# A change to a kernel

A Trainium2 kernel in Tile for eight cores. Each change is traced through the code before it is run; then its result is given, and at the end why.

## The kernel

This version passes the check below. Parts that the changes do not touch are left out, as marked.

~~~python
import concourse.bass as bass
from concourse import mybir
from concourse.libnrt import PhysicalAddress, get_dma_mask_from_physical, logical_to_physical_core_id
from contextlib import ExitStack
BF = mybir.dt.bfloat16
F32 = mybir.dt.float32
AF = mybir.ActivationFunctionType
ALU = mybir.AluOpType
AX = mybir.AxisListType
N = 2708
D = 512
NC = 8
RQ = 340
RS = 352
NT = 22
QT = [(0, 0, 128), (1, 128, 128), (2, 256, 84)]
WQKV = ["L0_gnn_Wks", "L0_gnn_Wqs", "L0_gnn_Wvs"]
RG = [list(range(NC))]
EPS = 1e-5
M0, M1, M2 = list(range(0, 8)), list(range(8, 16)), list(range(16, 22))
GROUPS = {
    128: [[0, 1, 2, 3], [4, 5, 6, 7], [8, 9, 10, 11], [12, 13, 14, 15], [16, 17, 18, 19], [20, 21]],
    84: [list(range(0, 6)), list(range(6, 12)), list(range(12, 18)), list(range(18, 22))],
}
def input_shard_spec():
    return {}
class K:
    pass
def after(g, dma, name):
    g.tc.add_manual_dep(dma.ins, name, mybir.DependencyInfo(mybir.DependencyClass.Sync, mybir.DependencyReason.DATA))
def load_first(g):
    nc, ins, cst = g.nc, g.ins, g.cst
# ... lines 33 to 36 left out
    g.x = cst.tile([128, 3, D], BF, name="x_own")
    g.wqkv = g.big.tile([128, 3, 8, 4, 64], BF, name="wqkv", tag="pT")
# ... lines 39 to 42 left out
    g.adj = g.big.tile([128, 3, NC, RS], BF, name="adj_own", tag="rows", bufs=2)
# ... lines 44 to 48 left out
def load_w(g, i, key, h0, h1, eng=None):
    return (eng or g.nc.sync).dma_start(out=g.wqkv[:, i, h0:h1].rearrange("p h k c -> p h (k c)"), in_=g.ins[key][h0:h1].rearrange("h (p k) c -> p h (k c)", k=4))
def load_adj(g, t):
    nc, adj = g.nc, g.ins["adj"]
    qt, q0, sz = QT[t]
    return (nc.sync.dma_start(out=g.adj[0:sz, qt, 0:7, 0:RQ], in_=adj[bass.ds(g.start + q0, sz), 0:7 * RQ].rearrange("q (r c) -> q r c", c=RQ)),
            nc.sync.dma_start(out=g.adj[0:sz, qt, 7, 12:RQ], in_=adj[bass.ds(g.start + q0, sz), 7 * RQ:N]))
def load_second(g, name):
    ds = [load_w(g, 2, WQKV[2], 2, 8), *load_adj(g, 1), *load_adj(g, 2),
          load_w(g, 0, "L0_gnn_Wks", 4, 8), load_w(g, 1, "L0_gnn_Wqs", 4, 8)]
    for d in ds:
        after(g, d, name)
def load_third(g, name):
    nc, ins, cst = g.nc, g.ins, g.cst
    def w512(key, tag, bufs=1, src=None):
        t = cst.tile([128, 4, D], BF, name="w_" + key, tag=tag, bufs=bufs)
        src = ins[key] if src is None else src
        after(g, nc.sync.dma_start(out=t[:], in_=src.rearrange("(k p) o -> p k o", p=128)), name)
        return t
    g.wo = w512("wo", "wo", src=ins["L0_gnn_Wo"].rearrange("h k o -> (h k) o"))
    g.w1 = w512("L1_gnn_W", "wraw", 2)
    g.w3 = w512("L3_gnn_W", "wraw", 2)
    g.e = w512("L2_gnn_edge_w", "w_e")
    g.load_w2 = lambda: w512("L2_gnn_weight", "wraw", 2)
    def row(key, src):
        t = cst.tile([128, D], BF, name=key)
        after(g, nc.sync.dma_start(out=t[:], in_=src.to_broadcast([128, D])), name)
        return t
    g.b1 = row("b1", ins["L1_gnn_b"][:].unsqueeze(0))
    g.b3 = row("b3", ins["L3_gnn_b"][:].unsqueeze(0))
    g.b2 = row("b2", ins["L2_gnn_bias"][:].unsqueeze(0))
    g.nw = row("nw", ins["L2_gnn_node_w"].rearrange("d o -> o d"))
def load_diagonal(g):
    g.diag = g.work.tile([128, 6, 128], BF, name="diag", tag="adj_rem", bufs=2)
    for qt, q0, sz in QT:
        g.nc.sync.dma_start(out=g.diag[0:sz, qt, 0:sz], in_=g.ins["adj"][bass.ds(g.start + q0, sz), bass.ds(g.start + q0, sz)])
def constants(g):
    nc, cst = g.nc, g.cst
    nc.scalar.preload_act_table_set("natural_log_exp_and_others")
    g.idf = cst.tile([128, 128], F32, name="idf")
    nc.gpsimd.memset(g.idf[:], 0.0)
    nc.gpsimd.affine_select(out=g.idf[:], in_=g.idf[:], compare_op=ALU.not_equal, fill=1.0, base=0, pattern=[[-1, 128]], channel_multiplier=1)
    g.idb = cst.tile([128, 128], BF, name="idb")
    nc.vector.tensor_copy(out=g.idb[:], in_=g.idf[:])
    g.eps = cst.tile([128, 1], F32, name="eps")
    nc.gpsimd.memset(g.eps[:], EPS)
    g.ones_f = cst.tile([128, 128], F32, name="ones_f")
    nc.gpsimd.memset(g.ones_f[:], 1.0)
    g.ones_b = cst.tile([128, 128], BF, name="ones_b")
    nc.gpsimd.memset(g.ones_b[:], 1.0)
    g.rden = cst.tile([128, 3, 8], F32, name="rden")
    nc.gpsimd.memset(g.rden[:], 1.0)
    g.dinv = cst.tile([128, 3], F32, name="dinv")
    nc.gpsimd.memset(g.dinv[:], 1.0)
def psum_b(g, dt=F32):
    n = 512 if dt == F32 else 1024
    if g.ps2 is None:
        return g.psb.tile([128, n], dt, name="pB", tag="B")
    return g.ps2.tile([128, n], dt, name="pW", tag="W", bufs=2)
def psum_c(g, dt=F32):
    return g.ps2.tile([128, 512 if dt == F32 else 1024], dt, name="pC", tag="C", bufs=6)
def psum_a(g, dt=F32):
    return g.psa.tile([128, 2, 512 if dt == F32 else 1024], dt, name="pA", tag="A")
def psum_1(g, dt=F32):
    g.turn1 = (g.turn1 + 1) % 5
    if g.turn1 < 3:
        return psum_a(g, dt)[:, 0]
    return g.psb.tile([128, 512 if dt == F32 else 1024], dt, name="pB", tag="BO"[g.turn1 - 3])
def pack_shared(eng, rem, t):
    eng(out=rem.rearrange("p a (r b) -> p a r b", b=16), in_=t[:, :, 256:RS].rearrange("p r (a b) -> p a r b", b=16))
def adj_pack(g, t):
    qt, q0, sz = QT[t]
    rem = g.work.tile([128, 6, 128], BF, name="adj_rem", tag="adj_rem", bufs=2)
    pack_shared(g.nc.vector.tensor_copy, rem[0:sz], g.adj[0:sz, qt])
    return rem
def adj_transpose(g, t, rem, mts, ps, copies):
    nc = g.nc
    qt, q0, sz = QT[t]
    for i, mt in enumerate(mts):
        src = g.adj[0:sz, qt, mt % 8, (mt // 8) * 128:(mt // 8) * 128 + 128] if mt < 16 else rem[0:sz, mt - 16, :]
        nc.tensor.transpose(ps[:, i, 0:sz], src, g.idb[0:sz, 0:sz])
    n = len(mts) // len(copies)
    for c, eng in enumerate(copies):
        eng(out=g.adjT[:, mts[0] + c * n:mts[0] + c * n + n, q0:q0 + sz], in_=ps[:, c * n:c * n + n, 0:sz])
def sum_tile(g, part, mT, t, m0=0, m1=NT):
    qt, q0, sz = QT[t]
    with g.nc.allow_low_precision("sums of bf16 terms are made in fp32 and rounded once"):
        g.nc.vector.tensor_reduce(out=part[:, q0:q0 + sz], in_=mT[:, m0:m1, q0:q0 + sz].rearrange("p m q -> p q m"), axis=AX.X, op=ALU.add)
def sum_rows(g, out, part, more=None):
    nc = g.nc
    ps = psum_c(g)
    for t, (qt, q0, sz) in enumerate(QT):
        nc.tensor.matmul(ps[0:sz, qt:qt + 1], lhsT=part[:, q0:q0 + sz], rhs=g.ones_b[:, 0:1], start=True, stop=(more is None or t == 2), skip_group_check=True)
        if more is not None and t < 2:
            nc.tensor.matmul(ps[0:sz, qt:qt + 1], lhsT=more[:, q0:q0 + sz], rhs=g.ones_b[:, 0:1], start=False, stop=True, skip_group_check=True)
    for sz, a, b in ((128, 0, 2), (84, 2, 3)):
        nc.vector.tensor_copy(out=out[0:sz, a:b], in_=ps[0:sz, a:b])
def root_degrees(g):
    nc, cst = g.nc, g.cst
    g.degeps = cst.tile([128, 3], F32, name="degeps")
    g.droot = cst.tile([128, 3], F32, name="droot")
    nc.gpsimd.tensor_scalar(out=g.degeps[:], in0=g.dinv[:], scalar1=EPS, scalar2=None, op0=ALU.mult)
    nc.scalar.activation(out=g.droot[:], in_=g.dinv[:], func=AF.Ln)
    nc.scalar.activation(out=g.dinv[:], in_=g.droot[:], func=AF.Exp, scale=-0.5)
    nc.scalar.activation(out=g.droot[:], in_=g.droot[:], func=AF.Exp, scale=0.5)
def root_diagonals(g):
    nc = g.nc
    d = g.work.tile([128, 6, 128], BF, name="droot_diag", tag="adj_rem", bufs=2)
    g.ddiag = d
    f = g.ys.tile([128, D], F32, name="droot_full", tag="y")[:, 0:128]
    nc.gpsimd.tensor_scalar(out=f, in0=g.idf[:], scalar1=g.droot[:, 2:3], scalar2=None, op0=ALU.mult)
    nc.gpsimd.tensor_copy(out=d[:, 0], in_=f)
    nc.gpsimd.tensor_tensor(out=d[:, 1], in0=f, in1=d[:, 0], op=ALU.subtract)
def add_identity(g, op):
    nc = g.nc
    for t in range(2):
        own = g.adjT[:, bass.ds(g.pid_v + 8 * t, 1), 128 * t:128 * t + 128]
        nc.vector.tensor_tensor(out=own, in0=own, in1=g.idb[:].unsqueeze(1), op=op)
def transpose_weight(g, w, wt, k, ps=None, eng=None):
    nc = g.nc
    ps = psum_b(g, BF) if ps is None else ps
    for ot in range(4):
        nc.tensor.transpose(ps[:, ot * 128:ot * 128 + 128], w[:, ot, k * 128:k * 128 + 128], g.idb[:])
    (eng or nc.vector.tensor_copy)(out=wt[:, k, :], in_=ps[:, 0:512])
def edge_norm(g):
    nc, cst = g.nc, g.cst
    sq = g.work.tile([128, 6, 128], BF, name="edge_sq", tag="k_rem", bufs=2)
    rows = cst.tile([128, 4], F32, name="edge_rows")
    g.negc = cst.tile([128, 1], F32, name="negc")
    for k in range(4):
        nc.scalar.activation(out=sq[:, 0:4, :].rearrange("p a b -> p (a b)"), in_=g.e[:, k, :], func=AF.Square, accum_out=rows[:, k:k + 1])
    ps = psum_c(g)
    nc.tensor.matmul(ps[:, 0:4], lhsT=g.ones_f[:], rhs=rows[:], start=True, stop=True)
    nc.vector.tensor_reduce(out=g.negc[:], in_=ps[:, 0:4], axis=AX.X, op=ALU.add)
    nc.vector.tensor_scalar(out=g.negc[:], in0=g.negc[:], scalar1=-1.0, scalar2=None, op0=ALU.mult)
def fast_ok(g):
    nc = g.nc
    w = g.work.tile([128, 2 * RS], F32, name="ok_work", tag="k_own")
# ... lines 187 to 193 left out
    for qt, q0, sz in QT:
        nc.vector.scalar_tensor_tensor(out=junk[0:sz, 0:sz], in0=g.diag[0:sz, qt, 0:sz], scalar=1.0, in1=g.idb[0:sz, 0:sz], op0=ALU.mult, op1=ALU.mult, accum_out=v[0:sz, 27 + qt:28 + qt])
    nc.vector.tensor_tensor(out=lo, in0=v, in1=lo, op=ALU.is_ge)
    nc.vector.tensor_tensor(out=hi, in0=v, in1=hi, op=ALU.is_le)
    nc.vector.tensor_tensor(out=lo, in0=lo, in1=hi, op=ALU.mult)
    nc.vector.tensor_reduce(out=ok, in_=lo, axis=AX.X, op=ALU.min)
    return ok
def count_bad(g):
    nc = g.nc
    ps = psum_b(g)
    nc.tensor.matmul(ps[0:1, 0:NC], lhsT=g.ones_f[:, 0:1], rhs=g.okall[:, :, 0], start=True, stop=True)
    n = g.small.tile([1, 1], F32, name="n_ok", tag="n_ok", bufs=1)
    nc.vector.tensor_reduce(out=n[:], in_=ps[0:1, 0:NC], axis=AX.X, op=ALU.add)
    g.flag = g.cst.tile([1, 1], mybir.dt.int32, name="flag")
    nc.vector.tensor_scalar(out=g.flag[:], in0=n[:], scalar1=128.0 * NC - 0.5, scalar2=None, op0=ALU.is_lt)
def ln_moments(g, y, sz):
    nc, small = g.nc, g.small
    st = small.tile([128, 6], F32, name="bn", tag="bn")
    mv = small.tile([128, 2], F32, name="mv", tag="mv")
    nc.vector.bn_stats(out=st[0:sz], in_=y[0:sz, :])
    nc.vector.bn_aggr(out=mv[0:sz], in_=st[0:sz])
    return mv
def ln_scale(g, mv, sz, eps=None):
    nc = g.nc
    eps = g.eps[0:sz] if eps is None else eps
    rs = g.small.tile([128, 1], F32, name="rs", tag="rs")
    nc.scalar.activation(out=rs[0:sz], in_=mv[0:sz, 1:2], func=AF.Ln, bias=eps)
    nc.scalar.activation(out=rs[0:sz], in_=rs[0:sz], func=AF.Exp, scale=-0.5)
    return rs
def ln_stats(g, y, sz):
    mv = ln_moments(g, y, sz)
    return mv, ln_scale(g, mv, sz)
def normal(eng, out, y, mv, rs, sz):
    eng.tensor_scalar(out=out, in0=y[0:sz, :], scalar1=mv[0:sz, 0:1], scalar2=rs[0:sz], op0=ALU.subtract, op1=ALU.mult)
def normal_act(g, out, y, mv, rs, sz):
    nc = g.nc
    nm = g.small.tile([128, 1], F32, name="nm", tag="nm")
    nc.vector.scalar_tensor_tensor(out=nm[0:sz], in0=mv[0:sz, 0:1], scalar=-1.0, in1=rs[0:sz], op0=ALU.mult, op1=ALU.mult)
    nc.scalar.activation(out=out, in_=y[0:sz, :], func=AF.Identity, scale=rs[0:sz], bias=nm[0:sz])
def send_row_tile(cc, sems, dst, src, t):
    if t == 2:
        cc.remote_dma_broadcast_einops(dst[:, 16:22, :], src[0:96, 2, :], remote_sem=sems[3], repeat="R (a b) f -> S (R b) a f", sizes={"a": 6, "b": 16})
        cc.wait_inc(sems[3], 16, acquire=[dst[:, 16:22, :]])
    elif t == 1:
        cc.remote_dma_broadcast_einops(dst[:, 8:16, :], src[:, 1, :], remote_sem=sems[2], repeat="R p f -> S p R f")
        cc.wait_inc(sems[2], 16, acquire=[dst[:, 8:16, :]])
    else:
        for h in range(2):
            cc.remote_dma_broadcast_einops(dst[:, 0:8, 256 * h:256 * h + 256], src[:, 0, 256 * h:256 * h + 256], remote_sem=sems[h], repeat="R p f -> S p R f")
            cc.wait_inc(sems[h], 16, acquire=[dst[:, 0:8, 256 * h:256 * h + 256]])
def row_tile(g, name, tag):
    t = g.rows.tile([128, 3, D], BF, name=name, tag=tag)
    g.nc.gpsimd.memset(t[64:96, 2, :], 0.0)
    return t
def attention(g):
    nc, tc, cst, work = g.nc, g.tc, g.cst, g.work
    wk, wq, wv = g.wqkv[:, 0], g.wqkv[:, 1], g.wqkv[:, 2]
    xT = work.tile([128, 4, RQ], BF, name="xT", tag="xT")
# ... lines 252 to 257 left out
    kown = work.tile([128, 4, RS], BF, name="k_own", tag="k_own")
    nc.gpsimd.memset(kown[:, :, RQ:RS], 0.0)
    q = work.tile([128, 4, RQ], BF, name="q_own", tag="q_own")
    vown = work.tile([128, 4, 2, 130], BF, name="v_own", tag="vown")
    vsh = work.tile([128, 4, 130], BF, name="v_shared", tag="vsh")
# ... lines 263 to 265 left out
    kall = [g.kh.tile([128, NC, RS], BF, name="k_all%d" % j, tag="kh%d" % j) for j in range(4)]
    vbuf = g.big.tile([128, NT * 520], BF, name="v_all", tag="rows", bufs=2)
# ... lines 268 to 271 left out
    def proj_qk(j, w, ps):
        for k in range(4):
            for h in range(2):
                nc.tensor.matmul(ps[64 * h:64 * h + 64, 0:RQ], lhsT=w[:, 2 * j + h, k, :], rhs=xT[:, k, :], start=(k == 0), stop=(k == 3))
    def proj_v(t, j0, j1, ps, eng):
        qt, q0, sz = QT[t]
        n = (j1 - j0) * 128
        for k in range(4):
            nc.tensor.matmul(ps[0:sz, 0:n], lhsT=xT[:, k, q0:q0 + sz], rhs=wv[:, 2 * j0:2 * j1, k, :], start=(k == 0), stop=(k == 3))
        dst = vsh[0:sz, j0:j1] if qt == 2 else vown[:, j0:j1, qt, :]
        return eng(out=dst.rearrange("p j (h c) -> p j h c", c=65)[:, :, :, 0:64], in_=ps[0:sz, 0:n].rearrange("p (j h c) -> p j h c", h=2, c=64))
    col = ExitStack()
    cc = col.enter_context(tc.collective(replica_groups=RG, shared_outs=[k[:] for k in kall] + [vbuf[:]], sems=11))
    def send_k(j):
        cc.remote_dma_broadcast_einops(kall[j][:], kown[:, j, :], remote_sem=cc.sems[j], repeat="R p f -> S p R f")
        cc.wait_inc(cc.sems[j], 16, acquire=[kall[j][:]])
    def send_v(j):
        cc.remote_dma_broadcast_einops(vall[:, j], vown[:, j], remote_sem=cc.sems[4 + j], repeat="R p t f -> S p R t f")
        cc.wait_inc(cc.sems[4 + j], 16, acquire=[vall[:, j]])
    def send_vsh(dst, src, sem):
        cc.remote_dma_broadcast_einops(dst, src, remote_sem=sem, repeat="R (a b) f -> S (R b) a f", sizes={"a": 6, "b": 16})
        cc.wait_inc(sem, 16, acquire=[dst])
    def pack_k(j):
        krem[j] = work.tile([128, 6, 128], BF, name="k_rem", tag="k_rem", bufs=2)
        pack_shared(nc.gpsimd.tensor_copy, krem[j][:], kall[j])
    ps = psum_1(g)
    proj_qk(0, wk, ps)
    nc.scalar.copy(out=kown[:, 0, 0:RQ], in_=ps[:, 0:RQ])
    send_k(0)
    ps = psum_1(g)
    proj_qk(0, wq, ps)
    nc.vector.tensor_copy(out=q[:, 0, :], in_=ps[:, 0:RQ])
    for t in range(3):
        ev = proj_v(t, 0, 1, psum_1(g), nc.vector.tensor_copy if t == 1 else nc.scalar.copy)
    send_v(0)
    send_vsh(vallsh0, vsh[0:96, 0, :], cc.sems[8])
    load_second(g, ev.ins.name)
    g.adjT = cst.tile([128, NT, RQ], BF, name="adjT")
    rem = adj_pack(g, 0)
    for mts, engs in ((M0, [nc.scalar.copy, nc.vector.tensor_copy]), (M1, [nc.scalar.copy, nc.vector.tensor_copy]), (M2, [nc.vector.tensor_copy])):
        adj_transpose(g, 0, rem, mts, psum_1(g, BF).rearrange("p (i c) -> p i c", c=128), engs)
    oT = work.tile([128, 4, RQ], BF, name="oT", tag="oT")
    order = [(j, t) for j in (0, 1) for t in range(3)] + [(j, t) for t in range(3) for j in (2, 3)]
    steps = [(j, t, gi) for j, t in order for gi in range(len(GROUPS[QT[t][2]]))]
    pt = {}
    ocur = {}
    def scores(j, t, gi):
        qt, q0, sz = QT[t]
        mts = GROUPS[sz][gi]
        s = psum_a(g)
        for i, mt in enumerate(mts):
            kc = kall[j][:, mt % 8, (mt // 8) * 128:(mt // 8) * 128 + 128] if mt < 16 else krem[j][:, mt - 16, :]
            for h in range(2):
                nc.tensor.matmul(s[:, h, i * sz:i * sz + sz], lhsT=kc[64 * h:64 * h + 64], rhs=q[64 * h:64 * h + 64, j, q0:q0 + sz], start=True, stop=True)
        n = len(mts)
        p = g.pp.tile([128, 2, 512], BF, name="p", tag="p")
        nc.scalar.activation(out=p[:, :, 0:n * sz], in_=s[:, :, 0:n * sz], func=AF.Exp, scale=0.125)
        pt[j, t, gi] = p
    def mask(j, t, gi, eng=None):
        qt, q0, sz = QT[t]
        mts = GROUPS[sz][gi]
        n = len(mts)
        eng = nc.vector if eng is None else eng
        pv = pt[j, t, gi][:, :, 0:n * sz].rearrange("p h (i q) -> p h i q", q=sz)
        eng.tensor_tensor(out=pv, in0=pv, in1=g.adjT[:, mts[0]:mts[0] + n, q0:q0 + sz].unsqueeze(1).to_broadcast([128, 2, n, sz]), op=ALU.mult)
    def values(j, mt, h):
        if mt < 16:
            return vall[:, j, mt % 8, mt // 8, 65 * h:65 * h + 65]
        if j == 0:
            return vallsh0[:, mt - 16, 65 * h:65 * h + 65]
        return vallsh[:, mt - 16, (2 * j - 2 + h) * 65:(2 * j - 2 + h) * 65 + 65]
    def av(d, j, t, gi):
        qt, q0, sz = QT[t]
        gs = GROUPS[sz]
        if gi == 0:
            ocur[0] = psum_a(g)[:, 0] if (j, t) == (3, 2) else g.psb.tile([128, 512], F32, name="o", tag="O")
        o = ocur[0]
        p = pt.pop((j, t, gi))
        for i, mt in enumerate(gs[gi]):
            for h in range(2):
                nc.tensor.matmul(o[0:sz, 65 * h:65 * h + 65], lhsT=p[:, h, i * sz:i * sz + sz], rhs=values(j, mt, h), start=(mt == 0 and h == 0), stop=(mt == NT - 1 and h == 1), skip_group_check=True)
        if gi == len(gs) - 1:
            normalise(d, j, t, o)
    pre, post, ons = [], [], []
    def normalise(d, j, t, o):
        qt, q0, sz = QT[t]
        ov = work.tile([128, 2, 65], F32, name="o_sb", tag="o_sb", bufs=2)
        rc = g.rden[:, qt, 2 * j:2 * j + 2]
        on = work.tile([128, 2, 64], BF, name="on", tag="on", bufs=4)
        nc.vector.tensor_copy(out=ov[0:sz].rearrange("p h c -> p (h c)"), in_=o[0:sz, 0:130])
        nc.vector.reciprocal(out=rc[0:sz], in_=ov[0:sz, :, 64])
        nc.vector.tensor_tensor(out=on[0:sz], in0=ov[0:sz, :, 0:64], in1=rc[0:sz].unsqueeze(2).to_broadcast([sz, 2, 64]), op=ALU.mult)
        ons.append((t, on))
        if j < 2 and t < 2 or j == 2:
            return
        done = list(ons)
        ons.clear()
        def finish():
            ps = psum_b(g, BF)
            for i, (u, tile) in enumerate(done):
                _, u0, us = QT[u]
                c0 = u0 if j < 2 else 128 * i
                nc.tensor.transpose(ps[:, c0:c0 + us], tile[0:us].rearrange("p h c -> p (h c)"), g.idb[0:us, 0:us])
            if j < 2:
                nc.vector.tensor_copy(out=oT[:, j, :], in_=ps[:, 0:RQ])
            else:
                nc.vector.tensor_copy(out=oT[:, 2:4, q0:q0 + sz], in_=ps[:, 0:256].rearrange("p (j c) -> p j c", c=128)[:, :, 0:sz])
        if j < 3:
            pre.append((d + 2, finish))
        else:
            post.append((d + 1, finish))
        if j == 3:
            st = {}
            def project():
                ps = psum_b(g)
                for i in range(4):
                    nc.tensor.matmul(ps[0:sz, :], lhsT=oT[:, i, q0:q0 + sz], rhs=g.wo[:, i, :], start=(i == 0), stop=(i == 3))
                y = g.ys.tile([128, D], F32, name="y", tag="y")
                nc.vector.tensor_tensor(out=y[0:sz, :], in0=ps[0:sz, :], in1=g.x[0:sz, qt, :], op=ALU.add)
                st["y"] = y
                st["mv"] = ln_moments(g, y, sz)
            def scale():
                st["rs"] = ln_scale(g, st["mv"], sz)
            def send():
                normal(nc.vector, g.x1b[0:sz, qt, :], st["y"], st["mv"], st["rs"], sz)
                send_row_tile(g.cc1, g.cc1.sems, g.x1all, g.x1b, t)
                if t < 2:
                    normal(nc.gpsimd, g.x1f[0:sz, qt, :], st["y"], st["mv"], st["rs"], sz)
                else:
                    normal_act(g, g.x1f[0:sz, qt, :], st["y"], st["mv"], st["rs"], sz)
            pre.append((d + 2, project))
            post.extend([(d + 2, scale), (d + 3, send)])
    def run_k(j):
        ps = psum_b(g)
        proj_qk(j, wk, ps)
        nc.vector.tensor_copy(out=kown[:, j, 0:RQ], in_=ps[:, 0:RQ])
    def run_q(j):
        ps = psum_b(g)
        proj_qk(j, wq, ps)
        nc.vector.tensor_copy(out=q[:, j, :], in_=ps[:, 0:RQ])
    def degree(t):
        qt, q0, sz = QT[t]
        if t == 0:
            g.degs = work.tile([128, 3, RS], BF, name="degrees", tag="k_own")
        a = g.adj[0:sz, qt]
        for n in (4, 2):
            nc.gpsimd.tensor_tensor(out=a[:, 0:n], in0=a[:, 0:n], in1=a[:, n:2 * n], op=ALU.add)
        nc.gpsimd.tensor_tensor(out=g.degs[0:sz, qt], in0=a[:, 0], in1=a[:, 1], op=ALU.add)
    rems = {}
    def run_adj(t, mts):
        if mts[0] == 0:
            rems[t] = adj_pack(g, t)
        ps = psum_b(g, BF)[:].rearrange("p (i c) -> p i c", c=128)
        adj_transpose(g, t, rems[t], mts, ps, [nc.vector.tensor_copy])
    def run_v(t, j0, j1):
        return proj_v(t, j0, j1, psum_b(g), nc.vector.tensor_copy)
    def run_v1():
        ps = psum_b(g)
        for t, (qt, q0, sz) in enumerate(QT):
            for k in range(4):
                nc.tensor.matmul(ps[0:sz, 128 * t:128 * t + 128], lhsT=xT[:, k, q0:q0 + sz], rhs=wv[:, 2:4, k, :], start=(k == 0), stop=(k == 3), skip_group_check=True)
        ev = nc.vector.tensor_copy(out=vown[:, 1].rearrange("p t (h c) -> p t h c", c=65)[:, :, :, 0:64], in_=ps[:, 0:256].rearrange("p (t h c) -> p t h c", h=2, c=64))
        nc.vector.tensor_copy(out=vsh[0:84, 1].rearrange("p (h c) -> p h c", c=65)[:, :, 0:64], in_=ps[0:84, 256:384].rearrange("p (h c) -> p h c", c=64))
        send_v(1)
        send_vsh_pairs(1, 2, cc.sems[9])
        return ev
    def send_vsh_pairs(j0, j1, sem):
        send_vsh(vallsh[:, :, 130 * j0 - 130:130 * j1 - 130], vsh[0:96, j0:j1, :].rearrange("p j c -> p (j c)"), sem)
    def open_x1():
        col.close()
        g.x1f = g.rows.tile([128, 3, D], F32, name="x1f", tag="xf")
        g.x1b = row_tile(g, "x1b", "xb")
        g.x1all = g.big.tile([128, NT, D], BF, name="x1_all", tag="rows", bufs=2)
        g.col1 = ExitStack()
        g.cc1 = g.col1.enter_context(tc.collective(replica_groups=RG, shared_outs=[g.x1all[:]], sems=4))
    g.w1T = cst.tile([128, 4, D], BF, name="w1T")
    g.w3T = cst.tile([128, 4, D], BF, name="w3T")
    jobs = {
        0: [lambda: run_k(1), lambda: send_k(1)], 1: [lambda: run_q(1)], 2: [lambda: load_third(g, run_v1().ins.name)],
        3: [lambda: run_adj(1, M0)], 4: [lambda: run_adj(1, M1)], 5: [lambda: run_adj(1, M2)],
        6: [lambda: run_adj(2, M0)], 7: [lambda: run_adj(2, M1)], 8: [lambda: run_adj(2, M2), lambda: pack_k(1)],
        9: [lambda: run_k(2), lambda: send_k(2)], 10: [lambda: run_q(2), lambda: load_diagonal(g)],
        11: [lambda: run_k(3), lambda: send_k(3)], 12: [lambda: run_q(3)],
        13: [lambda: run_v(0, 2, 4), lambda: degree(0)], 14: [lambda: run_v(1, 2, 4), lambda: send_v(2), lambda: send_v(3)],
        15: [lambda: run_v(2, 2, 4), lambda: send_vsh_pairs(2, 4, cc.sems[10]), lambda: pack_k(2), lambda: degree(1)],
        16: [lambda: pack_k(3), lambda: degree(2), open_x1],
        17: [lambda: nc.gpsimd.tensor_scalar(out=g.b1[:], in0=g.b1[:], scalar1=1.0 / 128, scalar2=None, op0=ALU.mult)],
    }
    more = [lambda k=k: transpose_weight(g, g.w1, g.w1T, k) for k in range(4)]
    for d, job in zip((17, 18, 19, 21), more):
        jobs.setdefault(d, []).append(job)
    pack_k(0)
    nav, masked = 0, set()
    for n in range(0, len(steps) + 6, 2):
        d = n // 2
        if n < len(steps):
            scores(*steps[n])
            scores(*steps[n + 1])
        while pre and pre[0][0] <= d:
            pre.pop(0)[1]()
        lag = 6
        while nav < min(n + 2 - lag, len(steps)):
            av(d, *steps[nav])
            nav += 1
        for job in jobs.get(d, ()):
            job()
        while post and post[0][0] <= d:
            post.pop(0)[1]()
        for i in range(n - 2, n if n + 2 < len(steps) else n + 2):
            if 0 <= i < len(steps) and steps[i] not in masked:
                masked.add(steps[i])
                mask(*steps[i], nc.gpsimd if i in (5, 9, 12, 15) else None)
    return [p[2] for p in sorted([(d, 0, f) for d, f in pre] + [(d, 1, f) for d, f in post], key=lambda p: p[0:2])]
class Aggregate:
    def __init__(self, g, rows, rhs, own=None):
        self.g, self.rows, self.rhs, self.own = g, rows, rhs, own
        self.acc = [psum_c(g) for _ in range(4)]
        self.out = g.work.tile([128, 4, RQ], BF, name="aggT", tag="aggT")
    def first(self, hooks={}, c0=0, c1=RQ, part=(0, 1, 2, 3)):
        nc = self.g.nc
        for f in part:
            for mt in range(8):
                for hook in hooks.get(8 * f + mt, ()):
                    hook()
                nc.tensor.matmul(self.acc[f][:, c0:c1], lhsT=self.rows[:, mt, f * 128:f * 128 + 128], rhs=self.rhs[:, mt, c0:c1],
                                 start=(mt == 0 and c0 == 0), stop=False, skip_group_check=True)
    def second(self, t, hooks={}):
        nc = self.g.nc
        qt, q0, sz = QT[t]
        for f in range(4):
            for mt in range(8, 16):
                for hook in hooks.get(8 * f + mt - 8, ()):
                    hook()
                nc.tensor.matmul(self.acc[f][:, q0:q0 + sz], lhsT=self.rows[:, mt, f * 128:f * 128 + 128], rhs=self.rhs[:, mt, q0:q0 + sz],
                                 start=False, stop=False, skip_group_check=True)
    def tail(self, t, part=(0, 1, 2, 3)):
        nc = self.g.nc
        qt, q0, sz = QT[t]
        for f in part:
            a = self.acc[f][:, q0:q0 + sz]
            if self.own is not None and t == 2:
                nc.tensor.matmul(a, lhsT=self.own[0:sz, qt, f * 128:f * 128 + 128], rhs=self.g.idb[0:sz, 0:sz], start=False, stop=False, skip_group_check=True)
            for mt in range(16, 22):
                nc.tensor.matmul(a, lhsT=self.rows[:, mt, f * 128:f * 128 + 128], rhs=self.rhs[:, mt, q0:q0 + sz],
                                 start=False, stop=(mt == 21 and t == 2), skip_group_check=True)
            nc.scalar.copy(out=self.out[:, f, q0:q0 + sz], in_=a)
    def start_linear(self, bias):
        ps = psum_b(self.g)
        self.g.nc.tensor.matmul(ps[:], lhsT=self.g.ones_b[:], rhs=bias[:], start=True, stop=False, skip_group_check=True)
        return ps
    def linear(self, t, w, ps=None):
        g, nc = self.g, self.g.nc
        qt, q0, sz = QT[t]
        first = ps is None
        ps = psum_b(g) if first else ps
        for k in range(4):
            nc.tensor.matmul(ps[0:sz, :], lhsT=self.out[:, k, q0:q0 + sz], rhs=w[:, k, :], start=(k == 0 and first), stop=(k == 3), skip_group_check=not first)
        return ps
class Edges:
    def __init__(self, g):
        self.g = g
        self.pT = g.big.tile([128, NT, RQ], BF, name="pT", tag="pT")
    def scores(self, mts, q0, qn):
        g, nc = self.g, self.g.nc
        s = psum_c(g)
        n = len(mts)
        for i, mt in enumerate(mts):
            for k in range(4):
                lhs = g.h[mt // 8][:, mt % 8, k, :] if mt < 16 else self.rem[:, k, mt - 16, :]
                nc.tensor.matmul(s[:, i * qn:i * qn + qn], lhsT=lhs, rhs=g.hq[:, k, q0:q0 + qn], start=(k == 0), stop=(k == 3), skip_group_check=True)
        sl = self.pT[:, mts[0]:mts[0] + n, q0:q0 + qn]
        nc.scalar.activation(out=sl, in_=s[:, 0:n * qn].rearrange("p (i q) -> p i q", q=qn), func=AF.Exp, bias=g.negc[:])
        nc.vector.tensor_tensor(out=sl, in0=sl, in1=g.adjT[:, mts[0]:mts[0] + n, q0:q0 + qn], op=ALU.mult)
    def early(self, i):
        if not self.g.safe:
            self.scores(list(range(4 * (i % 2), 4 * (i % 2) + 4)), 128 * (i // 2), 128)
    def rest(self, sm):
        g, nc = self.g, self.g.nc
        self.rem = g.kh.tile([128, 4, 6, 128], BF, name="h_rem", tag="kh3")
        self.part = g.ys.tile([128, 2 * D], BF, name="row_part", tag="y")
        self.more = g.ys.tile([128, 2 * D], BF, name="row_more", tag="y")
        for t, q0 in ((0, 0), (1, 128)):
            self.scores([8, 9, 10, 11], q0, 128)
            self.scores([12, 13, 14, 15], q0, 128)
            if t == 0:
                for k in range(4):
                    nc.vector.tensor_copy(out=self.rem[:, k].rearrange("p a (r b) -> p a r b", b=16), in_=g.h[2][:, :, k, :].rearrange("p r (a b) -> p a r b", b=16))
            sum_tile(g, self.part, self.pT, t, 0, 16)
        next(sm)
        for m0, m1 in ((0, 6), (6, 12), (12, 18), (18, 22)):
            self.scores(list(range(m0, m1)), 256, 84)
        sum_tile(g, self.part, self.pT, 2)
        for t, q0 in ((0, 0), (1, 128)):
            self.scores([16, 17, 18, 19], q0, 128)
            self.scores([20, 21], q0, 128)
            sum_tile(g, self.more, self.pT, t, 16, 22)
def layer1(g, hooks):
    nc, tc, work = g.nc, g.tc, g.work
    ag = Aggregate(g, g.x1all, g.adjT)
    g.x2f = g.rows.tile([128, 3, D], F32, name="x2f", tag="xf")
    g.x2b = row_tile(g, "x2b", "xb")
    g.x2all = g.big.tile([128, NT, D], BF, name="x2_all", tag="rows", bufs=2)
    g.h = [g.kh.tile([128, NC, 4, 128 if t < 2 else 96], BF, name="h_all%d" % t, tag="kh%d" % t) for t in range(3)]
    hown = work.tile([128, 2, 4, 128], BF, name="h_own", tag="vown")
    hownr = work.tile([128, 4, 96], BF, name="h_own_r", tag="vsh")
    nc.gpsimd.memset(hownr[:, :, 84:96], 0.0)
    g.hq = work.tile([128, 4, RQ], BF, name="hq", tag="xT")
    g.z = work.tile([128, 3], F32, name="z")
    g.zall = work.tile([128, NC, 3], F32, name="z_all")
    nc.gpsimd.memset(g.z[:], -1e30)
    x2T = {}
    ln = {}
    def moments(t, ps):
        qt, q0, sz = QT[t]
        y = g.ys.tile([128, D], F32, name="y", tag="y")
        nc.vector.scalar_tensor_tensor(out=y[0:sz, :], in0=ps[0:sz, :], scalar=0.0, in1=g.x1f[0:sz, qt, :], op0=ALU.max, op1=ALU.add)
        mv = ln_moments(g, y, sz)
        ln[t] = y, mv, ln_scale(g, mv, sz)
    def norm(t):
        qt, q0, sz = QT[t]
        normal(nc.vector, g.x2b[0:sz, qt, :], *ln[t], sz)
        normal(nc.gpsimd, g.x2f[0:sz, qt, :], *ln[t], sz)
    def transpose(t):
        qt, q0, sz = QT[t]
        pt = psum_b(g, BF)
        for k in range(4):
            nc.tensor.transpose(pt[:, k * 128:k * 128 + sz], g.x2b[0:sz, qt, k * 128:k * 128 + 128], g.idb[0:sz, 0:sz])
        x2T[t] = work.tile([128, 4, 128], BF, name="x2T", tag="x2T", bufs=2)
        nc.scalar.copy(out=x2T[t][:, :, 0:sz], in_=pt[:, 0:512].rearrange("p (k c) -> p k c", c=128)[:, :, 0:sz])
    def edge(t):
        qt, q0, sz = QT[t]
        ps = psum_b(g)
        for d in range(4):
            for k in range(4):
                nc.tensor.matmul(ps[:, d * 128:d * 128 + sz], lhsT=g.e[:, k, d * 128:d * 128 + 128], rhs=x2T[t][:, k, 0:sz], start=(k == 0), stop=(k == 3), skip_group_check=True)
        src = ps[:].rearrange("p (k c) -> p k c", c=128)[:, :, 0:sz]
        if t == 2:
            nc.scalar.copy(out=hownr[:, :, 0:sz], in_=src)
            cc.remote_dma_broadcast_einops(g.h[2][:], hownr[:], remote_sem=cc.sems[2], repeat="R p k f -> S p R k f")
            cc.wait_inc(cc.sems[2], 16, acquire=[g.h[2][:]])
            nc.vector.tensor_copy(out=g.hq[:, :, q0:q0 + sz], in_=hownr[:, :, 0:sz])
        else:
            nc.scalar.copy(out=hown[:, t], in_=src)
            cc.remote_dma_broadcast_einops(g.h[t][:], hown[:, t], remote_sem=cc.sems[t], repeat="R p k f -> S p R k f")
            cc.wait_inc(cc.sems[t], 16, acquire=[g.h[t][:]])
            nc.vector.tensor_copy(out=g.hq[:, :, q0:q0 + sz], in_=hown[:, t])
    def w3(k):
        transpose_weight(g, g.w3, g.w3T, k, psum_c(g, BF), nc.vector.tensor_copy if k < 2 else nc.scalar.copy)
    at = (0, 14, 19, 20, 21)
    hooks = {i: [h] for i, h in zip(at[-len(hooks):], hooks)} if hooks else {}
    if not g.safe:
        def degrees():
            for sz, a, b in ((128, 0, 2), (84, 2, 3)):
                nc.vector.tensor_reduce(out=g.dinv[0:sz, a:b], in_=g.degs[0:sz, a:b], axis=AX.X, op=ALU.add)
                nc.vector.tensor_scalar(out=g.dinv[0:sz, a:b], in0=g.dinv[0:sz, a:b], scalar1=1.0, scalar2=None, op0=ALU.add)
        hooks[24] = [degrees]
    ag.first(hooks, 0, 256)
    g.col1.close()
    col = ExitStack()
    cc = col.enter_context(tc.collective(replica_groups=RG, shared_outs=[g.x2all[:], g.zall[:]] + [h[:] for h in g.h], sems=8))
    ag.second(0)
    ag.second(1)
    ps0 = ag.start_linear(g.b1)
    ag.tail(0)
    ag.first({}, 256, RQ, (0, 1))
    moments(0, ag.linear(0, g.w1T, ps0))
    ag.first({}, 256, RQ, (2, 3))
    ps1 = ag.start_linear(g.b1)
    if not g.safe:
        root_degrees(g)
    ag.tail(1)
    norm(0)
    ag.second(2, {8: [lambda: moments(1, ag.linear(1, g.w1T, ps1)), lambda: transpose(0)]})
    edge(0)
    ag.tail(2)
    norm(1)
    ps2 = ag.start_linear(g.b1)
    moments(2, ag.linear(2, g.w1T, ps2))
    w3(0)
    transpose(1)
    w3(1)
    w3(2)
    if not g.safe:
        edge_norm(g)
    edge(1)
    norm(2)
    w3(3)
    g.edges = Edges(g)
    g.edges.early(0)
    transpose(2)
    g.edges.early(1)
    edge(2)
    g.edges.early(2)
    g.edges.early(3)
    tmp = g.ys.tile([128, D], F32, name="ztmp", tag="y")
    for qt, q0, sz in QT:
        nc.vector.scalar_tensor_tensor(out=tmp[0:sz], in0=g.x2f[0:sz, qt, :], scalar=1.0, in1=g.nw[0:sz, :], op0=ALU.mult, op1=ALU.mult, accum_out=g.z[0:sz, qt:qt + 1])
    cc.remote_dma_broadcast_einops(g.zall[:], g.z[:], remote_sem=cc.sems[7], repeat="R p t -> S p R t")
    cc.wait_inc(cc.sems[7], 16, acquire=[g.zall[:]])
    for t in range(3):
        send_row_tile(cc, cc.sems[3:7], g.x2all, g.x2b, t)
    col.close()
def node_softmax(g):
    nc, work, small, z, zall = g.nc, g.work, g.small, g.z, g.zall
    zf = zall[:].rearrange("p r t -> p (r t)")
    g.na = na = work.tile([128, 3], F32, name="na")
    nc.vector.memset(zall[0:12, 7, 0:1], -1e30)
    mx = small.tile([128, 1], F32, name="zmx", tag="zmx", bufs=1)
    nc.vector.tensor_reduce(out=mx[:], in_=zf, axis=AX.X, op=ALU.max)
    yield
    ps = psum_b(g)
    nc.tensor.transpose(ps[0:1, 0:128], mx[:], g.idf[:])
    m1 = small.tile([1, 1], F32, name="zm1", tag="zm1", bufs=1)
    nc.vector.tensor_reduce(out=m1[:], in_=ps[0:1, 0:128], axis=AX.X, op=ALU.max, negate=True)
    yield
    ps2 = psum_b(g)
    nc.tensor.matmul(ps2[:, 0:1], lhsT=g.ones_f[0:1, :], rhs=m1[:], start=True, stop=True)
    nm = small.tile([128, 1], F32, name="znm", tag="znm", bufs=1)
    nc.vector.tensor_copy(out=nm[:], in_=ps2[:, 0:1])
    ez = work.tile([128, NC * 3], F32, name="ez")
    sm = small.tile([128, 1], F32, name="zsm", tag="zsm", bufs=1)
    nc.scalar.activation(out=ez[:], in_=zf, func=AF.Exp, bias=nm[:], accum_out=sm[:])
    nc.scalar.activation(out=na[:], in_=z[:], func=AF.Exp, bias=nm[:])
    yield
    ps3 = psum_b(g)
    nc.tensor.matmul(ps3[:, 0:1], lhsT=g.ones_f[:], rhs=sm[:], start=True, stop=True)
    rz = small.tile([128, 1], F32, name="zrz", tag="zrz", bufs=1)
    nc.vector.reciprocal(out=rz[:], in_=ps3[:, 0:1])
    nc.vector.tensor_scalar(out=na[:], in0=na[:], scalar1=rz[:], scalar2=None, op0=ALU.mult)
    yield
def layer2(g):
    nc, tc, work = g.nc, g.tc, g.work
    g.w2 = g.load_w2()
    pT = g.edges.pT
    sm = node_softmax(g)
    if g.safe:
        safe_edges(g, pT)
        next(sm)
        part, more = g.ys.tile([128, 2 * D], BF, name="row_part", tag="y"), None
        for t in range(3):
            sum_tile(g, part, pT, t)
    else:
        g.edges.rest(sm)
        part, more = g.edges.part, g.edges.more
    ag = Aggregate(g, g.x2all, pT)
    ag.first({28: [lambda: next(sm)]}, 0, 256)
    ag.second(0)
    r = g.small.tile([128, 3], F32, name="r2", tag="r2")
    def row_scale():
        g.rs2 = g.cst.tile([128, 3], F32, name="rs2")
        nc.gpsimd.memset(g.rs2[:], 1.0)
        sum_rows(g, g.rs2, part, more)
        for sz, a, b in ((128, 0, 2), (84, 2, 3)):
            if g.safe:
                nc.vector.tensor_scalar(out=g.rs2[0:sz, a:b], in0=g.rs2[0:sz, a:b], scalar1=1e-30, scalar2=None, op0=ALU.max)
            nc.vector.reciprocal(out=r[0:sz, a:b], in_=g.rs2[0:sz, a:b])
            nc.vector.tensor_tensor(out=r[0:sz, a:b], in0=r[0:sz, a:b], in1=g.na[0:sz, a:b], op=ALU.mult)
    xb2 = g.rows.tile([128, 3, D], F32, name="xb2", tag="xf")
    for qt, q0, sz in QT:
        nc.gpsimd.tensor_tensor(out=xb2[0:sz, qt, :], in0=g.x2f[0:sz, qt, :], in1=g.b2[0:sz, :], op=ALU.add)
    g.x3f = g.rows.tile([128, 3, D], F32, name="x3f", tag="xf")
    g.y3b = row_tile(g, "y3b", "xb")
    if not g.safe:
        g.okall = g.work.tile([128, 2 * RQ], F32, name="ok_all", tag="q_own")[:, 0:NC].unsqueeze(2)
    g.y3all = g.big.tile([128, NT, D], BF, name="y3_all", tag="rows", bufs=2)
    col = ExitStack()
    cc = col.enter_context(tc.collective(replica_groups=RG, shared_outs=[g.y3all[:]], sems=4))
    ln = {}
    def moments(t, ps):
        qt, q0, sz = QT[t]
        y = g.ys.tile([128, D], F32, name="y", tag="y")
        nc.vector.scalar_tensor_tensor(out=y[0:sz, :], in0=ps[0:sz, :], scalar=r[0:sz, qt:qt + 1], in1=xb2[0:sz, qt, :], op0=ALU.mult, op1=ALU.add)
        mv = ln_moments(g, y, sz)
        ln[t] = y, mv, ln_scale(g, mv, sz)
    root_diagonals(g)
    def norm(t):
        qt, q0, sz = QT[t]
        y, mv, rs = ln[t]
        rd = g.small.tile([128, 1], F32, name="rd", tag="rd")
        nc.vector.tensor_tensor(out=rd[0:sz], in0=rs[0:sz], in1=g.dinv[0:sz, qt:qt + 1], op=ALU.mult)
        normal(nc.vector, g.y3b[0:sz, qt, :], y, mv, rd, sz)
        send_row_tile(cc, cc.sems, g.y3all, g.y3b, t)
        rq = g.small.tile([128, 1], F32, name="rq", tag="rq")
        nc.vector.tensor_tensor(out=rq[0:sz], in0=rs[0:sz], in1=g.droot[0:sz, qt:qt + 1], op=ALU.mult)
        normal_act(g, g.x3f[0:sz, qt, :], y, mv, rq, sz)
    ag.tail(0)
    ag.second(1, {0: [lambda: next(sm)], 24: [lambda: next(sm)]})
    row_scale()
    add_identity(g, ALU.add)
    moments(0, ag.linear(0, g.w2))
    ag.tail(1)
    norm(0)
    ag.first({}, 256, RQ)
    moments(1, ag.linear(1, g.w2))
    ag.second(2)
    norm(1)
    ag.tail(2)
    moments(2, ag.linear(2, g.w2))
    norm(2)
    if not g.safe:
        g.ok = fast_ok(g)
    col.close()
def layer3(g):
    nc, tc = g.nc, g.tc
    ag = Aggregate(g, g.y3all, g.adjT, own=g.y3b)
    fin = g.rows.tile([128, 3, D], BF, name="fin", tag="xb")
    out = g.outs[0]
    fall = g.big.tile([128, 3, NC, D], BF, name="fin_all", tag="rows", bufs=2)
    col = ExitStack()
    cc = col.enter_context(tc.collective(replica_groups=RG, shared_outs=[fall[:]] + ([] if g.safe else [g.okall]), sems=4))
    if not g.safe:
        cc.remote_dma_broadcast_einops(g.okall, g.ok, remote_sem=cc.sems[3], repeat="R p f -> S p R f")
        cc.wait_inc(cc.sems[3], 16, acquire=[g.okall])
    ln = {}
    def moments(t, ps):
        qt, q0, sz = QT[t]
        y = g.ys.tile([128, D], F32, name="y", tag="y")
        nc.vector.scalar_tensor_tensor(out=y[0:sz, :], in0=g.b3[0:sz, :], scalar=g.droot[0:sz, qt:qt + 1], in1=ps[0:sz, :], op0=ALU.mult, op1=ALU.add)
        nc.vector.scalar_tensor_tensor(out=y[0:sz, :], in0=y[0:sz, :], scalar=0.0, in1=g.x3f[0:sz, qt, :], op0=ALU.max, op1=ALU.add)
        mv = ln_moments(g, y, sz)
        ln[t] = y, mv, ln_scale(g, mv, sz, g.degeps[0:sz, qt:qt + 1])
    def last(t):
        qt, q0, sz = QT[t]
        y = g.ys.tile([128, D], F32, name="y", tag="y")
        st = g.small.tile([128, 2, 6], F32, name="bn2", tag="bn2", bufs=1)
        mv = g.small.tile([128, 2], F32, name="mv", tag="mv")
        halves = []
        for c in (0, 256):
            ps = psum_c(g)
            for i in range(2):
                nc.tensor.matmul(ps[0:sz, 0:256], lhsT=g.ddiag[0:sz, i, 0:sz], rhs=g.b3[0:sz, c:c + 256], start=(i == 0), stop=False)
            halves.append((c, ps))
        for i, (c, ps) in enumerate(halves):
            for k in range(4):
                nc.tensor.matmul(ps[0:sz, 0:256], lhsT=ag.out[:, k, q0:q0 + sz], rhs=g.w3T[:, k, c:c + 256], start=False, stop=(k == 3))
            nc.vector.scalar_tensor_tensor(out=y[0:sz, c:c + 256], in0=ps[0:sz, 0:256], scalar=0.0, in1=g.x3f[0:sz, qt, c:c + 256], op0=ALU.max, op1=ALU.add)
            nc.vector.bn_stats(out=st[0:sz, i], in_=y[0:sz, c:c + 256])
        nc.vector.bn_aggr(out=mv[0:sz], in_=st[0:sz])
# ... lines 810 to 827 left out
    def store(t):
        qt, q0, sz = QT[t]
        nc.sync.dma_start(out=out[0:7 * RQ, :].rearrange("(r q) f -> q r f", q=RQ)[q0:q0 + sz, :, :], in_=fall[0:sz, t, 0:7, :])
        p0 = 12 if t == 0 else 0
        nc.sync.dma_start(out=out[7 * RQ - 12 + q0 + p0:7 * RQ - 12 + q0 + sz, :], in_=fall[p0:sz, t, 7, :])
# ... lines 833 to 857 left out
def safe_attention(g):
    nc, tc, cst, work = g.nc, g.tc, g.cst, g.work
    bc = lambda k: g.ps2.tile([128, 512], F32, name="pC", tag="C", bufs=6)
    g.wqkv = g.big.tile([128, 3, 8, 4, 64], BF, name="wqkv_s", tag="pT")
# ... lines 862 to 864 left out
    xT = work.tile([128, 4, RQ], BF, name="xT_s", tag="xT")
# ... lines 866 to 870 left out
    kown = g.safe_pool.tile([128, NC, RS], BF, name="k_own_s", tag="p_s")[:, 0:4]
    nc.gpsimd.memset(kown[:, :, RQ:RS], 0.0)
    q = g.safe_pool.tile([128, 4, RQ], BF, name="q_own_s")
    vown = g.safe_pool.tile([128, NT * 128], BF, name="v_own_s", tag="pt_s")[:, 0:3 * D].rearrange("p (t f) -> p t f", f=D)
    nc.gpsimd.memset(vown[64:96, 2, :], 0.0)
    kall = [g.kh.tile([128, NC, RS], BF, name="k_all_s%d" % j, tag="kh%d" % j) for j in range(4)]
    vall = g.big.tile([128, NT, D], BF, name="v_all_s", tag="rows", bufs=2)
    col = ExitStack()
    cc = col.enter_context(tc.collective(replica_groups=RG, shared_outs=[k[:] for k in kall] + [vall[:]], sems=8))
# ... lines 880 to 887 left out
        cc.wait_inc(cc.sems[j], 16, acquire=[kall[j][:]])
# ... lines 889 to 896 left out
    g.x1f = g.rows.tile([128, 3, D], F32, name="x1f_s", tag="xf")
    g.x1b = row_tile(g, "x1b_s", "xb")
    on = g.safe_pool.tile([128, 8, 64], BF, name="on_s")
    for t in range(3):
        qt, q0, sz = QT[t]
        nm = safe_mask(g, t, True)
        for h in range(8):
            j, b = h // 2, 64 * (h % 2)
            pt = safe_rows(g, t, nm, 0.125, lambda ps, r: nc.tensor.matmul(
                ps[0:sz, 0:RS], lhsT=q[b:b + 64, j, q0:q0 + sz], rhs=kall[j][b:b + 64, r, :], start=True, stop=True))
            o = bc(0)
# ... lines 908 to 910 left out
            ov = g.small.tile([128, 65], F32, name="ov_s", tag="ov_s")
            nc.vector.tensor_copy(out=ov[0:sz], in_=o[0:sz, 0:65])
            rc = g.small.tile([128, 1], F32, name="rc_s", tag="rc_s")
            nc.vector.reciprocal(out=rc[0:sz], in_=ov[0:sz, 64:65])
            nc.vector.tensor_scalar(out=on[0:sz, h, :], in0=ov[0:sz, 0:64], scalar1=rc[0:sz], scalar2=None, op0=ALU.mult)
        oT = g.ys.tile([128, 4, 128], BF, name="oT_s", tag="y")
        ps = psum_b(g, BF)
# ... lines 918 to 923 left out
        y = g.ys.tile([128, D], F32, name="y", tag="y")
# ... lines 925 to 928 left out
    g.x1all = g.big.tile([128, NT, D], BF, name="x1_all_s", tag="rows", bufs=2)
    g.col1 = ExitStack()
    cc = g.col1.enter_context(tc.collective(replica_groups=RG, shared_outs=[g.x1all[:]], sems=4))
    for t in range(3):
        send_row_tile(cc, cc.sems, g.x1all, g.x1b, t)
def safe_mask(g, t, diagonal):
    nc, adj = g.nc, g.ins["adj"]
    qt, q0, sz = QT[t]
    nm = g.safe_pool.tile([128, NC, RS], BF, name="nm_s", tag="nm_s")
# ... lines 938 to 944 left out
    nc.vector.tensor_scalar(out=nm[0:sz], in0=nm[0:sz], scalar1=0.0, scalar2=None, op0=ALU.is_gt)
    nc.vector.tensor_scalar(out=nm[0:sz], in0=nm[0:sz], scalar1=1.0, scalar2=1e30, op0=ALU.subtract, op1=ALU.mult)
    return nm
def safe_rows(g, t, nm, scale, matmul):
    nc = g.nc
    qt, q0, sz = QT[t]
    s = g.safe_pool.tile([128, NC, RS], F32, name="s_s", tag="s_s")
# ... lines 952 to 956 left out
    mx = g.small.tile([128, 1], F32, name="mx_s", tag="mx_s")
    nc.vector.tensor_reduce(out=mx[0:sz], in_=flat, axis=AX.X, op=ALU.max)
    nc.vector.tensor_scalar(out=mx[0:sz], in0=mx[0:sz], scalar1=-scale, scalar2=None, op0=ALU.mult)
    p = g.safe_pool.tile([128, NC, RS], BF, name="p_s", tag="p_s")
    nc.scalar.activation(out=p[0:sz].rearrange("p r c -> p (r c)"), in_=flat, func=AF.Exp, scale=scale, bias=mx[0:sz])
    rem = g.work.tile([128, 6, 128], BF, name="p_rem_s", tag="adj_rem", bufs=2)
    pack_shared(nc.vector.tensor_copy, rem[0:sz], p[0:sz])
    pt = g.safe_pool.tile([128, NT, 128], BF, name="pt_s", tag="pt_s")
# ... lines 965 to 971 left out
def safe_edges(g, pT):
    nc = g.nc
    for t in range(3):
        qt, q0, sz = QT[t]
        def matmul(ps, r):
            for u, c0, n in ((0, 0, 128), (1, 128, 128), (2, 256, 96)):
                for k in range(4):
                    nc.tensor.matmul(ps[0:sz, c0:c0 + n], lhsT=g.hq[:, k, q0:q0 + sz], rhs=g.h[u][:, r, k, :], start=(k == 0), stop=(k == 3), skip_group_check=True)
        pt = safe_rows(g, t, safe_mask(g, t, False), 1.0, matmul)
        nc.vector.tensor_tensor(out=pT[:, :, q0:q0 + sz], in0=pt[:, :, 0:sz], in1=g.adjT[:, :, q0:q0 + sz], op=ALU.mult)
def pools(g, st, ys):
    for name, bufs in (("work", 1), ("big", 1), ("kh", 1), ("rows", 2), ("ys", ys), ("small", 3)):
        setattr(g, name, st.enter_context(g.tc.sbuf_pool(name=name, bufs=bufs)))
# ... lines 985 to 987 left out
    g.tc, g.nc, g.ins, g.outs = tc, nc, ins, outs
# ... lines 989 to 991 left out
        g.cst = en(tc.sbuf_pool(name="cst", bufs=1))
# ... lines 993 to 1020 left out
~~~

## The check

Each version is built for the chip and then run in the instruction-level simulator with its race detector on. The run must end, and the outputs must be finite and agree with the reference within bounds. A version can fail by a data race, a semaphore race, a deadlock, NaN or inf, wrong values, a read of memory that it has not written, or a refusal by the build. The simulator fills memory that was never written with NaN and refuses most reads of bytes that still belong to an earlier tile. Tile gives a tile its slot at its first write; tiles of one tag take their slots in the order in which the code first writes them, while other ready work may be reordered; a deadlock over slots is found when the kernel is built.

## Change 1, to the kernel above

~~~diff
--- before.py
+++ after.py
@@ -450,15 +450,15 @@
         0: [lambda: run_k(1), lambda: send_k(1)], 1: [lambda: run_q(1)], 2: [lambda: load_third(g, run_v1().ins.name)],
         3: [lambda: run_adj(1, M0)], 4: [lambda: run_adj(1, M1)], 5: [lambda: run_adj(1, M2)],
         6: [lambda: run_adj(2, M0)], 7: [lambda: run_adj(2, M1)], 8: [lambda: run_adj(2, M2), lambda: pack_k(1)],
-        9: [lambda: run_k(2), lambda: send_k(2)], 10: [lambda: run_q(2), lambda: load_diagonal(g)],
-        11: [lambda: run_k(3), lambda: send_k(3)], 12: [lambda: run_q(3)],
-        13: [lambda: run_v(0, 2, 4), lambda: degree(0)], 14: [lambda: run_v(1, 2, 4), lambda: send_v(2), lambda: send_v(3)],
-        15: [lambda: run_v(2, 2, 4), lambda: send_vsh_pairs(2, 4, cc.sems[10]), lambda: pack_k(2), lambda: degree(1)],
-        16: [lambda: pack_k(3), lambda: degree(2), open_x1],
-        17: [lambda: nc.gpsimd.tensor_scalar(out=g.b1[:], in0=g.b1[:], scalar1=1.0 / 128, scalar2=None, op0=ALU.mult)],
+        9: [lambda: run_k(2), lambda: send_k(2)], 11: [lambda: run_q(2), lambda: load_diagonal(g)],
+        12: [lambda: run_v(0, 2, 4)], 13: [lambda: run_v(1, 2, 4), lambda: send_v(2), lambda: send_v(3), lambda: degree(0)],
+        14: [lambda: run_k(3), lambda: send_k(3), lambda: pack_k(2), lambda: degree(1)],
+        15: [lambda: run_v(2, 2, 4), lambda: send_vsh_pairs(2, 4, cc.sems[10])], 16: [lambda: run_q(3), lambda: degree(2)],
+        17: [lambda: pack_k(3), open_x1],
+        18: [lambda: nc.gpsimd.tensor_scalar(out=g.b1[:], in0=g.b1[:], scalar1=1.0 / 128, scalar2=None, op0=ALU.mult)],
     }
     more = [lambda k=k: transpose_weight(g, g.w1, g.w1T, k) for k in range(4)]
-    for d, job in zip((17, 18, 19, 21), more):
+    for d, job in zip((19, 22, 25, 27), more):
         jobs.setdefault(d, []).append(job)
     pack_k(0)
     nav, masked = 0, set()
@@ -658,10 +658,10 @@
     w3(3)
     g.edges = Edges(g)
     g.edges.early(0)
+    g.edges.early(1)
     transpose(2)
-    g.edges.early(1)
+    g.edges.early(2)
     edge(2)
-    g.edges.early(2)
     g.edges.early(3)
     tmp = g.ys.tile([128, D], F32, name="ztmp", tag="y")
     for qt, q0, sz in QT:
~~~

### Trace

1. The hunks, in order.
 - Jobs table: `run_q(2)` and `load_diagonal` move from d=10 to 11 (`q`, tag `adj_rem`). `run_k(3)`/`send_k(3)` move from 11 to 14 (`kown`, `kall[3]`, `sems[3]`). `run_q(3)` moves from 12 to 16. The `run_v(0/1,2,4)` jobs move to 12 and 13, and `send_v(2)`, `send_v(3)` to 13; `run_v(2,2,4)` stays at 15. `pack_k(2)` moves to 14 and `pack_k(3)` to 17 (tag `k_rem`). `degree(0)` stays at 13, `degree(1)` moves to 14, `degree(2)` stays at 16 (tag `k_own`, `g.adj`). `open_x1` moves to 17 and the `b1` scaling to 18.
 - The `w1` transposes move from 17, 18, 19, 21 to 19, 22, 25, 27 (tag `B`, `w1T`).
 - layer1: `early(1)` moves before `transpose(2)`, and `early(2)` before `edge(2)` (tag `C`, `pT`, `hq`, `g.h`).

2. Step numbers. `order` gives j=0 steps 0-15, j=1 steps 16-31, (2,0) 32-37, (3,0) 38-43, (2,1) 44-49, (3,1) 50-55, (2,2) 56-59, (3,2) 60-63. At trip d the code traces `scores` for 2d and 2d+1, then `av` for steps below 2d-4, then the jobs. First trip d=0: scores 0 and 1, no `av`. At d=16: scores 32 and 33, `av` up to 27. Last trip, n=68, d=34: no scores, and `av` has reached step 63 at d=34 (limit 64).

3. Are q, k and krem written before their first reads? For j=2, step 32 is at d=16: `run_k(2)`/`send_k(2)` at 9, `run_q(2)` at 11. `krem[2]` is first read at step 36 (mt 16), d=18, and packed at 14. For j=3, step 38 is at d=19: `run_k(3)` at 14, `run_q(3)` at 16. `krem[3]` is first read at step 42, d=21, and packed at 17. Every producer is traced before its consumer.

4. Tag `k_rem`, two slots. `krem[2]` takes the slot of `krem[0]`, last read in steps 14-15 at d=7. `krem[3]` takes that of `krem[1]`, whose last reads are steps 30 and 31 (groups 12-17 and 18-21) at d=15. `pack_k(3)` at 17 comes after both.

5. Values. `av` of step 32 needs 32 < 2d-4, so d=19. `vall[:, 2]` and `vall[:, 3]` need `vown[:, 2:4]` for qt 0 and 1: written at d=12 and 13, and within d=13 `run_v(1,2,4)` precedes both sends. `vallsh` is sent at 15 directly after `run_v(2,2,4)`; mt 16 of step 36 is consumed at d=21. Each send has its own semaphore: `sems[3]` for k3, `sems[6]` and `sems[7]` for v2 and v3, `sems[10]` for the shared tail. Reordering the sends lets no increment satisfy another wait, and all cores trace the same order.

6. The tag `k_own`. `kown` is `work.tile(..., tag="k_own")`, and `work` has bufs 1. `degree(0)` makes `g.degs = work.tile([128, 3, RS], BF, name="degrees", tag="k_own")` and writes it through `nc.gpsimd.tensor_tensor(out=g.degs[0:sz, qt], ...)` at d=13. Before the change the last use of `kown` was `send_k(3)` at d=11. Now `nc.vector.tensor_copy(out=kown[:, j, 0:RQ], ...)` and `send_k(3)` come at d=14, after the first write of `degs` in the code. Does `degs` overwrite `kown`, or does it lock up?

7. Overwriting first. A slot is given at the first write and only once the earlier tile is released, and that release depends on all accessors of the earlier tile, so also on the d=14 copy and DMA. `degs` therefore cannot receive the slot while `kown` is in use. No stale read and no race follow.

8. Deadlock next. The third add of `degree(0)` waits for the release of `kown`; the release waits for `run_k(3)`'s copy and `send_k(3)`. Does either of those need `degs`? `run_k(3)` reads `wk` and `xT`, takes a `B` tile, and writes `kown[:, 3]`. The last `B` tiles before it belong to `run_v`, `run_q` and `finish`, none of which reads `degs` or the summed `g.adj`. `send_k(3)` reads `kown[:, 3]` and writes `kall[3]`. `degs` is next touched by `degree(1)`, `degree(2)` and `degrees()` in layer1. No edge goes back from `degs` to `kown`, so the slot graph has no cycle.

9. One doubt remains: Pool is a FIFO queue, and if the stalled add were placed ahead of work that `send_k(3)` needs on the same queue, there would be a loop. An instruction without a slot is not placed, and other ready work may be reordered past it. `kown` was first written long before `degs`, so the order within the tag holds. Only a strict program order on Pool would close the loop, and the printed code imposes none.

10. `degree` against `g.adj`. The in-place adds on `g.adj` come at 13, 14 and 16; the last reads by `run_adj` are at d=7. `x1all` takes the slot of `adj` in tag `rows` (bufs 2, the other slot being `vbuf`). `degree(2)` at 16 is traced before `open_x1` at 17, so the release of `adj` waits only on the delayed `degree` chain, which ends after `send_k(3)`. No cycle.

11. `open_x1` at 17 calls `col.close()`. All sends of `cc` are traced by d=15, and `pack_k(3)` precedes it in the same list. The first user of `g.cc1` is the `send` of (3,0): step 43 is consumed at d=24, so `send` is due at 27. It sees `x1f`, `x1b` and `cc1` already made.

12. `load_diagonal`: in `adj_rem` (bufs 2) the order stays rem0, rem1, rem2, diag; diag takes rem1's slot, last read at d=5. `b1` is scaled at 18 and first used by `start_linear` in layer1. The four `w1` transposes read `g.w1` loaded at d=2, end at d=27 within the loop to 34, and each fills and drains its own `B` tile; `w1T` is read only in layer1. The delay keeps the `wraw` slot of `w1` longer, but `w2`, the third tile of the tag, is loaded only in layer2.

13. layer1. `early(1)` uses mts 4-7 at q0=0: `g.h[0]` and `hq[:, :, 0:128]`, both from `edge(0)`. `early(2)` uses mts 0-3 at q0=128: `g.h[0]` again, and `hq[:, :, 128:256]`, written by `nc.vector.tensor_copy(out=g.hq[:, :, q0:q0 + sz], in_=hown[:, t])` in `edge(1)`, traced before `early(0)`. `negc` comes from `edge_norm`, also earlier. Nothing from `edge(2)` is needed.

14. PSUM there: `psum_c` has six slots and the four accumulators are finished by `ag.tail(2)`. `transpose(2)` and `edge(2)` take `psum_b` tiles under another tag, so no tile is held across the moved calls. In safe mode `early` does nothing.

15. Forecast. The riskiest access is the first write of `g.degs` at d=13 ahead of `kown`'s last uses at d=14. It is closed by the release rule together with the independence of `run_k(3)`/`send_k(3)` from `degs`; the residual risk is a build-time deadlock if Pool order were rigid. All other moves keep producers ahead of consumers. A pass is expected.

Verdict before the run: it passes the check (chance of passing: 66 in 100).

### Result

The version deadlocked.

~~~text
concourse.bass_interp.DeadlockException: Deadlock detected!
Tile w_L2_gnn_weight_2554 (needed by I-2555, InstDMACopy from kernel.py::66) is waiting for a slot of tag 'wraw' of pool 'cst' (bufs=2); all of that tag's slots are held by w_L1_gnn_W_420, w_L3_gnn_W_422.
Tile degrees_1007 (needed by I-1010, InstTensorTensor from kernel.py::419) is waiting for a slot of tag 'k_own' of pool 'work' (bufs=1); all of that tag's slots are held by k_own_208.
If the tiles on a line above must be live at the same time, raise bufs= for their tag or give some of them another tag.
Core 0, ins I-1070, InstRemoteDMABroadcastHostgenTriggerAnt from kernel.py::286 deadlocked waiting for instruction I-1010, InstTensorTensor from kernel.py::419 to start in instruction I-1070
Core 0, ins I-1071, InstRemoteWaitInc from kernel.py::287 deadlocked waiting for instruction I-1070, InstRemoteDMABroadcastHostgenTriggerAnt from kernel.py::286 to complete in instruction I-1071
Core 0, ins I-1073, InstTensorCopy from kernel.py::118 deadlocked waiting for instruction I-1071, InstRemoteWaitInc from kernel.py::287 to start in instruction I-1073
Core 0, ins I-1074, InstTensorTensor from kernel.py::418 deadlocked waiting for instruction I-1073, InstTensorCopy from kernel.py::118 to start in instruction I-1074
Core 0, ins I-1075, InstTensorTensor from kernel.py::418 deadlocked waiting for instruction I-1074, InstTensorTensor from kernel.py::418 to complete in instruction I-1075
Core 0, ins I-1076, InstTensorTensor from kernel.py::419 deadlocked waiting for instruction I-1074, InstTensorTensor from kernel.py::418 to complete in instruction I-1076
Core 0, ins I-1076, InstTensorTensor from kernel.py::419 deadlocked waiting for instruction I-1075, InstTensorTensor from kernel.py::418 to complete in instruction I-1076
Core 0, ins I-1127, InstRemoteDMABroadcastHostgenTriggerAnt from kernel.py::292 deadlocked waiting for instruction I-1071, InstRemoteWaitInc from kernel.py::287 to start in instruction I-1127
[cut]
~~~

## Trying a fix

I-1010 is the third add of `degree(0)`, the first write of `degs`; `k_own` has one slot, held by `k_own_208`. I-1070, the send of `send_k(3)`, waits for I-1010 to start: the send stands behind that add in Pool's order. The slot frees only after the same send has read `kown`, so the two close a ring. I-1073 (`pack_k(2)`), I-1074 to I-1076 (`degree(1)`) and I-1127 (`send_vsh`) queue behind; the message is cut there. The `wraw` line follows, since the transposes of `w1` and `w3`, whose tiles hold the slots that `w2` needs, come after the stalled work. Change 1 set this off by moving `run_k(3)`/`send_k(3)` from 11 to 14 while `degree(0)` stayed at 13. Step 9 dismissed this loop. A repair must put `degree(0)` after `send_k(3)` and before `degree(1)`, which uses `g.degs`; trip 14 permits that with every other move kept.

~~~diff
--- before.py
+++ after.py
@@ -452,6 +452,6 @@
         6: [lambda: run_adj(2, M0)], 7: [lambda: run_adj(2, M1)], 8: [lambda: run_adj(2, M2), lambda: pack_k(1)],
         9: [lambda: run_k(2), lambda: send_k(2)], 11: [lambda: run_q(2), lambda: load_diagonal(g)],
-        12: [lambda: run_v(0, 2, 4)], 13: [lambda: run_v(1, 2, 4), lambda: send_v(2), lambda: send_v(3), lambda: degree(0)],
-        14: [lambda: run_k(3), lambda: send_k(3), lambda: pack_k(2), lambda: degree(1)],
+        12: [lambda: run_v(0, 2, 4)], 13: [lambda: run_v(1, 2, 4), lambda: send_v(2), lambda: send_v(3)],
+        14: [lambda: run_k(3), lambda: send_k(3), lambda: pack_k(2), lambda: degree(0), lambda: degree(1)],
         15: [lambda: run_v(2, 2, 4), lambda: send_vsh_pairs(2, 4, cc.sems[10])], 16: [lambda: run_q(3), lambda: degree(2)],
         17: [lambda: pack_k(3), open_x1],
~~~

Every access of `kown` now precedes the first write of `degs` in the code, so Pool issues the send before it stalls on the slot. `degree(0)` still creates `g.degs` before `degree(1)` and `degree(2)`, and `g.adj` was last read by `run_adj` at 7. No tile or byte is added. `pack_k(3)` at 17 follows the last reads of `krem[1]` at 15. The remaining risk is a second fault in the delayed transposes or the reordered `early` calls, which looks small. Chance of passing: 88 in 100.

The patched version passed the check.

The pass confirms that `degree(0)` behind `send_k(3)` removes the ring, and that the `wraw` line needed no mend of its own. The patch cures the fault for the check; it was not run on a chip. It gives up only the place of `degree(0)` at 13, where its first two adds could run ahead of that send. The moved transposes and `early` calls passed as part of the whole; no run tested them alone. No other printed place shows the same inversion. The patch is one repair among several: the sentence that a repair must put `degree(0)` after `send_k(3)` is too strong, since the message itself offers a larger `bufs=` or another tag, which were not tried.

## Why change 1 failed

The deciding rule comes from the message: where Pool keeps code order, as here between I-1010 and I-1070, a remote broadcast trigger may not start before an earlier Pool instruction, even one that is stalled on a slot. Where that order holds, such a trigger therefore cannot be the work that frees that slot. That the edge is Pool's queue order is likely, since the message names no engine. Before the change the table protected these lines: `send_k(3)` stood at 11 and `degree(0)` at 13, so `kown`'s last reader was ahead of the first write of `degs`.

On a chip. The build stops while the instructions are being ordered, so no program exists and nothing reaches a chip.

The trace in hindsight. Steps 6 to 8 found the right pair, `degs` at d=13 and `kown` at d=14, but step 8 searched only for data edges and closed with "the slot graph has no cycle". Step 9 then asked the deciding question and dismissed it: "An instruction without a slot is not placed, and other ready work may be reordered past it", and "the printed code imposes none". That extended the reordering of other ready work to a remote broadcast trigger without checking whether it keeps its place behind earlier Pool work. Step 10's "No cycle" leaned on the same belief and falls with it. Step 15 carried the doubt as a residual risk and still forecast a pass.

The printed code showed the inversion: tag `k_own` in a pool of bufs 1, the second tile's first write on `nc.gpsimd`, and the first tile's last reader `cc.remote_dma_broadcast_einops(kall[j][:], kown[:, j, :], ...)` traced later. Steps 12 to 14, on the `w1` transposes and the `early` calls, agree with the run: the patched version passed with those lines unchanged.

To carry over. When a job is moved so that a new tile of a one-slot tag is first written by `nc.gpsimd` before the old tile's last use in code order, check whether that last use, or any work that it waits for, is a remote broadcast. Do not take plain Pool work to be free of this order: the message also shows I-1073 and I-1074, plain Pool instructions, waiting for an earlier instruction to start. Here the trigger had to wait for the earlier Pool write, so no reordering could break the cycle.
